# A change to a kernel

A Trainium2 kernel in Tile for eight cores. Each change is traced through the code before it is run; then its result is given, and at the end why.

## The inputs

From the reference program:

~~~python
kernel_name = 'mk_cond_resid_d2_seqx_r2_7f5997'
_drawn_inputs = setup_float32
def setup_float32(seed: int=0):
    np.random.seed(seed)
    _w = jnp.asarray
    def _rec_inputs():
        import jax
        import jax.numpy as jnp
        _rk = jax.random.key(0)
        x = -0.000125 + 0.9999 * jax.random.normal(jax.random.fold_in(_rk, 1), (8, 512, 512), jnp.float32)
        _lenS = 512 - jax.random.randint(jax.random.fold_in(_rk, 7), (8,), 0, max(1, 512 // 4) + 1, jnp.int32)
        _lenS2 = 512 - jax.random.randint(jax.random.fold_in(_rk, 8), (8,), 0, max(1, 512 // 4) + 1, jnp.int32)
        cond_1024 = 0.00513981 + 1.0024 * jax.random.normal(jax.random.fold_in(_rk, 11), (8, 512), jnp.float32)
        return (x, cond_1024)
    x, cond_1024 = _rec_inputs()
    def _L0_cond_setup():
        import jax, jax.numpy as jnp
        import numpy as np
        IN_FEATURES = 512
        OUT_FEATURES = 512
        BATCH = 32
        SEQ = 512
        EPS = 1e-08
        key = jax.random.key(0)
        k1, k2, k3 = jax.random.split(key, 3)
        Efou = jax.random.normal(k1, (BATCH, SEQ, IN_FEATURES), dtype=jnp.float32)
        y = jax.random.normal(k2, (BATCH, IN_FEATURES), dtype=jnp.float32)
        weight = jax.random.normal(k3, (IN_FEATURES, OUT_FEATURES), dtype=jnp.float32)
        return {'Efou': Efou, 'y': y, 'weight': weight}
    _L0_cond_all = _L0_cond_setup()
    _L0_cond_in = {k: v for k, v in _L0_cond_all.items() if k in ('weight',)}
    del _L0_cond_all
    def _L1_cond_setup():
        import jax, jax.numpy as jnp
        import numpy as np
        EPS = 1e-08
        key = jax.random.key(0)
        ks = jax.random.split(key, 8)
        B, S, D, H = (8, 1024, 512, 512)
        scale = 1.0 / np.sqrt(D)
        return {'input_seq': jax.random.normal(ks[0], (B, S, D), dtype=jnp.float32), 'initial_hidden': jax.random.normal(ks[1], (B, H), dtype=jnp.float32), 'W_f': jax.random.normal(ks[2], (H, D), dtype=jnp.float32) * scale, 'b_f': jnp.zeros((H,), dtype=jnp.float32), 'W_i': jax.random.normal(ks[3], (H, D), dtype=jnp.float32) * scale, 'b_i': jnp.zeros((H,), dtype=jnp.float32), 'W_h': jax.random.normal(ks[4], (H, D), dtype=jnp.float32) * scale, 'b_h': jnp.zeros((H,), dtype=jnp.float32)}
    _L1_cond_all = _L1_cond_setup()
    _L1_cond_in = {k: v for k, v in _L1_cond_all.items() if k in ('W_f', 'b_f', 'W_i', 'b_i', 'W_h', 'b_h')}
    del _L1_cond_all
    return {'x': x, 'cond_1024': cond_1024, 'L0_cond_weight': _L0_cond_in['weight'], 'L1_cond_W_f': _L1_cond_in['W_f'], 'L1_cond_b_f': _L1_cond_in['b_f'], 'L1_cond_W_i': _L1_cond_in['W_i'], 'L1_cond_b_i': _L1_cond_in['b_i'], 'L1_cond_W_h': _L1_cond_in['W_h'], 'L1_cond_b_h': _L1_cond_in['b_h']}
def setup_float32(seed=0):
    import zlib
    import numpy as np
    out = dict(_drawn_inputs(seed))
    spreads = {'L1_cond_b_f': (0.0, 0.8), 'L1_cond_b_i': (0.0, 0.8), 'L1_cond_b_h': (0.0, 0.8)}
    factors = {'L1_cond_W_f': 6.228, 'L1_cond_W_i': 7.557, 'L1_cond_W_h': 4.47}
    for name, (base, spread) in spreads.items():
        noise = np.random.default_rng([zlib.crc32(name.encode()), seed]).standard_normal(out[name].shape)
        drawn = base * np.exp(spread * noise) if base else spread * noise
        out[name] = jnp.asarray(drawn.astype(out[name].dtype))
    for name, factor in factors.items():
        out[name] = (out[name] * factor).astype(out[name].dtype)
    return out
def setup_inputs():
    return {k: jnp.asarray(v).astype(jnp.bfloat16) for k, v in setup_float32(0).items()}
~~~

## The kernel

This version passes the check below.

~~~python
import math
from concourse import mybir
import concourse.bass as bass
from concourse.libnrt import (
    PhysicalAddress,
    get_dma_mask_from_physical,
    logical_to_physical_core_id,
)
ACT = mybir.ActivationFunctionType
OP = mybir.AluOpType
ET = mybir.EngineType
BF = mybir.dt.bfloat16
F32 = mybir.dt.float32
F16 = mybir.dt.float16
GATES = ("L1_cond_W_f", "L1_cond_W_i", "L1_cond_W_h")
EPS = 1e-8
BIG = 1e23
SCALE = 2.0**-63
P = 128
S = 512
D = 512
HC = 256
NH = D // HC
CORES = 8
DIE = 4
NT = D // P
INV = (2, 3)
FIRST = range(7)
ORDER = (0, 2, 1, 3)
def input_shard_spec():
    b = ("core_a", "core_b", "hbm")
    gate = (("core_a", "core_b"), "hbm")
    return {"x": (b, None, None), "cond_1024": (b, None), **{w: gate for w in GATES}}
def _target(arm):
    base = arm.logical - arm.logical % CORES
    return [
        logical_to_physical_core_id(base + r, arm.node_id_4, trn_type="TRN2")
        for r in range(CORES)
    ]
def _sem(n, rank):
    return 11 + FIRST.index(n) if n in FIRST and rank >= DIE else 3 + n
def _engines(arm, phys, ranks):
    return sum(bin(get_dma_mask_from_physical(phys[r], phys[0])).count("1") for r in ranks)
def kernel(tc, ins, outs):
    nc = tc.nc
    out = outs[0]
    x, cond, W = ins["x"], ins["cond_1024"], ins["L0_cond_weight"]
    gate_w = [ins[w] for w in GATES]
    gate_b = [ins["L1_cond_b_f"], ins["L1_cond_b_i"], ins["L1_cond_b_h"]]
    V, A, G, T = nc.vector, nc.scalar, nc.gpsimd, nc.tensor
    with (
        tc.sbuf_pool(name="sb", bufs=1) as sb,
        tc.tile_pool(name="ps", bufs=1, space=bass.MemoryType.PSUM) as ps,
    ):
        def t(name, shape, dt=BF):
            return sb.tile(shape, dt, name=name)
        def bank(tag, bufs):
            def make(name, shape=(P, 512), dt=F32):
                return ps.tile(list(shape), dt, name=name, tag=tag, bufs=bufs)
            return make
        atile, gtile = bank("a", 4), bank("g", 4)
        crow = t("crow", [NT, P])
        cbn = t("cbn", [P, 3 * NT])
        gn = t("gn", [P, 3, 2 * P])
        xn = t("xn", [P, 4, D])
        wn = t("wn", [P, 4, D])
        xv = x[0].rearrange("(c p) i -> p c i", p=P)
        wv = W.rearrange("(k p) o -> p k o", p=P)
        nc.sync.dma_start(out=xn[:, 0:2], in_=xv[:, 0:2])
        nc.sync.dma_start(out=crow[:], in_=cond.rearrange("u (k q) -> (u k) q", q=P))
        nc.sync.dma_start(out=xn[:, 2:4], in_=xv[:, 2:4])
        nc.sync.dma_start(out=wn[:, 0:1], in_=wv[:, 0:1])
        for g in range(3):
            nc.sync.dma_start(out=gn[:, g], in_=gate_w[g][:, :])
        for ks in (slice(1, 2), slice(2, 4)):
            nc.sync.dma_start(out=wn[:, ks], in_=wv[:, ks])
        ident = t("ident", [P, P])
        ones = t("ones", [P, 512])
        epsc = t("epsc", [P, 1], F32)
        h0 = t("h0", [P, NT], F32)
        cb = t("cb", [P, 3 * NT], F32)
        nb = t("nb", [P, 3 * NT], F32)
        ys = t("ys", [P, NT], F32)
        mine = [t(f"mine{g}", [P, 2 * P]) for g in range(3)]
        every = [t(f"every{g}", [P, CORES, 2 * P]) for g in range(3)]
        xT = t("xT", [P, 4, S])
        ws = t("ws", [P, 4, D])
        wsq = t("wsq", [P, 4, D])
        dl = t("dl", [P, NT], F32)
        dd = t("dd", [P, NT], F32)
        x1T = t("x1T", [P, 4, S])
        x1m = t("x1m", [P, 2, S])
        dh0 = t("dh0", [P, NT, P])
        pieces = [(hh, st) for hh in range(NH) for st in range(4)]
        big = [t(f"big{n}", [P, CORES, HC]) for n in range(len(pieces))]
        res = [t(f"res{n}", [P, HC]) for n in range(len(pieces))]
        rT = [t(f"rT{st}", [P, D]) for st in range(4)]
        tri = [t(f"tri{hh}", [P, P]) for hh in range(NH)]
        low = t("low", [P, P])
        pre = [t(f"pre{hh}", [P, 2, S + 1], F32) for hh in range(NH)]
        ep = [t(f"ep{hh}", [P, 2, S]) for hh in range(NH)]
        H = [
            dict(
                ab=t(f"ab{n}", [P, 2, S], BF if n in INV else F32),
                q=t(f"q{n}", [P, S]),
                u=t(f"u{n}", [P, S]),
                w=t(f"w{n}", [P, S], F32),
                sF=t(f"sF{n}", [P, 2, S], F32),
                lgF=t(f"lgF{n}", [P, 2, S], F32),
                pre=pre[n // 2][:, n % 2],
                ar=t(f"ar{n}", [P, S], F32),
                ic=t(f"ic{n}", [P, S]),
                cc=t(f"cc{n}", [P, S]),
                er=t(f"er{n}", [P, S]),
                ep=ep[n // 2][:, n % 2],
                rn=t(f"rn{n}", [P, S]),
            )
            for n in range(NT)
        ]
        with (
            tc.collective(
                replica_groups=[list(range(CORES))],
                shared_outs=[b[:] for b in every + big],
                sems=3 + len(pieces) + len(FIRST) + 1,
            ) as cc,
            tc.manual_schedule(engines={ET.PE, ET.Activation, ET.DVE, ET.Pool}),
        ):
            A.preload_act_table_set("natural_log_exp_and_others")
            G.memset(ident[:], 0.0)
            G.affine_select(out=ident[:], in_=ident[:], compare_op=OP.not_equal, fill=1.0, base=0, pattern=[[-1, P]], channel_multiplier=1)
            for g in range(3):
                G.dma_start(out=cbn[:, g * NT : (g + 1) * NT], in_=gate_b[g].rearrange("(k q) -> q k", q=P))
            V.memset(ones[:], 1.0)
            V.memset(epsc[:], EPS)
            for n in range(NT):
                V.memset(H[n]["pre"][:, 0:1], 0.0)
            V.memset(low[:], SCALE)
            all_k = [ones, low]
            for hh in range(NH):
                G.affine_select(out=tri[hh][:], in_=all_k[hh][:, 0:P], compare_op=OP.is_ge, fill=0.0, base=0, pattern=[[1, P]], channel_multiplier=-1)
            warm = atile("warm")
            def warmup(n):
                for _ in range(n):
                    T.matmul(warm[:], ones[:, 0:P], ones[:], start=True, stop=True)
            xp = [gtile(f"xp{k}", (P, 512), BF) for k in range(4)]
            def x_half(k, cs):
                for c in cs:
                    T.transpose(xp[k][:, c * P : (c + 1) * P], xn[:, c, k * P : (k + 1) * P], ident[:])
            mp = []
            def g_turn(g, make):
                mp.append(make(f"mp{g}", (P, 2 * P), BF))
                for k in range(2):
                    T.transpose(mp[g][:, k * P : (k + 1) * P], gn[:, g, k * P : (k + 1) * P], ident[:])
            def share(g, eng):
                eng(mine[g][:], mp[g][:])
                cc.remote_dma_broadcast_einops(every[g][:], mine[g][:], remote_sem=cc.sems[g], repeat="R p f -> S p R f")
            def scaled(k):
                V.tensor_scalar(ws[:, k], wn[:, k], ys[:, k : k + 1], None, OP.mult)
            warmup(4)
            for k in range(4):
                x_half(k, (0, 1))
            ccp = atile("ccp", (P, NT), BF)
            T.transpose(ccp[:], crow[:], ident[0:NT, 0:NT])
            V.tensor_scalar(ys[:], ccp[:], 1.0 / math.sqrt(D), None, OP.mult)
            V.tensor_copy(h0[:], ccp[:])
            x_half(0, (2, 3))
            V.tensor_copy(xT[:, 0, :], xp[0][:])
            g_turn(0, atile)
            share(0, V.tensor_copy)
            for k in (1, 2, 3):
                x_half(k, (2, 3))
            A.activation(ws[:, 0], wn[:, 0], ACT.Identity, scale=ys[:, 0:1])
            V.tensor_copy(xT[:, 1, :], xp[1][:])
            A.copy(xT[:, 2, :], xp[2][:])
            scaled(1)
            A.activation(wsq[:, 1], wn[:, 1], ACT.Square, scale=ys[:, 1:2])
            G.tensor_tensor(wsq[:, 0], ws[:, 0], ws[:, 0], OP.mult)
            x1p = [atile(f"x1p{o}") for o in range(4)]
            def mix(k, o):
                T.matmul(x1p[o][:], ws[:, k, o * P : (o + 1) * P], xT[:, k, :], start=(k == 0), stop=(k == 3))
            for o in range(4):
                mix(0, o)
            g_turn(1, gtile)
            share(1, A.copy)
            A.copy(xT[:, 3, :], xp[3][:])
            for o in range(4):
                mix(1, o)
            for k in (2, 3):
                scaled(k)
            for k in (2, 3):
                V.tensor_tensor(wsq[:, k], ws[:, k], ws[:, k], OP.mult)
            mix(2, 0)
            vps = gtile("vps")
            for q in range(4):
                for v in range(4):
                    T.matmul(vps[:, v : v + 1], wsq[:, q, v * P : (v + 1) * P], ones[:, 0:1], start=(q == 0 and v == 0), stop=(q == 3 and v == 3))
            mix(3, 0)
            for o in (1, 2, 3):
                mix(2, o)
                mix(3, o)
            A.activation(dl[:], vps[:, 0:NT], ACT.Ln, bias=epsc[:])
            A.activation(dd[:], dl[:], ACT.Exp, scale=-0.5)
            for o in (1, 3):
                A.activation(x1m[:, o // 2], x1p[o][:], ACT.Identity, scale=dd[:, o : o + 1])
            G.tensor_tensor(x1T[:, 1], x1m[:, 0], xT[:, 1], OP.add)
            for o in (0, 2):
                V.scalar_tensor_tensor(x1T[:, o], x1p[o][:], dd[:, o : o + 1], xT[:, o], OP.mult, OP.add)
            def gate(p, g, n, ks):
                for k in ks:
                    w = every[g][:, 2 * n + k // 2, (k % 2) * P : (k % 2 + 1) * P]
                    T.matmul(p[:], w, x1T[:, k], start=(k == ORDER[0]), stop=(k == ORDER[-1]))
            def bias(g, n):
                return cb[:, g * NT + n : g * NT + n + 1]
            def sigmoid(p, g, n):
                A.activation(H[n]["ab"][:, g], p[:], ACT.Sigmoid, bias=bias(g, n))
            def sums(n):
                h = H[n]
                V.scalar_tensor_tensor(h["sF"][:, 0], h["ab"][:, 0], EPS, h["ab"][:, 1], OP.add, OP.add)
                V.scalar_tensor_tensor(h["sF"][:, 1], h["sF"][:, 0], EPS, h["ab"][:, 0], OP.mult, OP.add)
            def exps(p, g, n):
                A.activation(H[n]["ab"][:, g], p[:], ACT.Exp, scale=-1.0, bias=nb[:, g * NT + n : g * NT + n + 1])
            def invert(n):
                ab = H[n]["ab"][:]
                V.tensor_scalar(ab, ab, BIG, 1.0, OP.min, OP.add)
            def widen(n):
                V.tensor_scalar(H[n]["u"][:], H[n]["ab"][:, 1], EPS, 1.0, OP.mult, OP.add)
            def product(n):
                V.tensor_tensor(H[n]["q"][:], H[n]["ab"][:, 0], H[n]["u"][:], OP.mult)
            def scale_b(n):
                G.tensor_scalar(H[n]["w"][:], H[n]["ab"][:, 1], 1.0 / EPS, 0.0, OP.mult, OP.add)
            def sum_b(n):
                H[n]["s"] = gtile(f"s{n}")
                T.matmul(H[n]["s"][:], ident[:], H[n]["ab"][:, 1], start=True, stop=False)
            def sum_q(n):
                T.matmul(H[n]["s"][:], ident[:], H[n]["q"][:], start=False, stop=True)
            def sum_F(n):
                G.tensor_tensor(H[n]["sF"][:, 1], H[n]["q"][:], H[n]["w"][:], OP.add)
            def log_s(n):
                A.activation(H[n]["lgF"][:, 0], H[n]["s"][:], ACT.Ln, scale=SCALE)
            def log_F(n):
                A.activation(H[n]["lgF"][:, 1], H[n]["sF"][:, 1], ACT.Ln, scale=EPS * SCALE)
            def logs(n):
                h = H[n]
                A.activation(h["lgF"][:], h["sF"][:], ACT.Ln)
            def prefix(n):
                h = H[n]
                V.tensor_tensor_scan(h["pre"][:, 1:], h["lgF"][:, 1], h["lgF"][:, 0], 0.0, OP.add, OP.subtract)
            def cand(n):
                h = H[n]
                cp = atile(f"cp{n}")
                gate(cp, 2, n, ORDER)
                return cp
            def cand_dve(n, cp, lo=0, hi=S):
                h = H[n]
                V.scalar_tensor_tensor(h["ic"][:, lo:hi], cp[:, lo:hi], bias(2, n), h["ab"][:, 0 if n in INV else 1, lo:hi], OP.add, OP.mult)
            def cand_act(n, cp, lo=0, hi=S):
                A.activation(H[n]["cc"][:, lo:hi], cp[:, lo:hi], ACT.Identity, bias=bias(2, n))
            def cand_pool(n, lo=0, hi=S):
                h = H[n]
                G.tensor_tensor(h["ic"][:, lo:hi], h["cc"][:, lo:hi], h["ab"][:, 0, lo:hi], OP.mult)
            def argument(n, eng, lo=0, hi=S):
                h = H[n]
                eng.tensor_tensor(h["ar"][:, lo:hi], h["pre"][:, lo:hi], h["lgF"][:, 0, lo:hi], OP.add)
            def decay(n, lo=0, hi=S):
                h = H[n]
                A.activation(h["er"][:, lo:hi], h["ar"][:, lo:hi], ACT.Exp, scale=-1.0, bias=h["pre"][:, S : S + 1])
            def weigh(n, lo=0, hi=S):
                h = H[n]
                V.tensor_tensor(h["rn"][:, lo:hi], h["ic"][:, lo:hi], h["er"][:, lo:hi], OP.mult)
            def carry(hh, lo=0, hi=S):
                A.activation(ep[hh][:, :, lo:hi], pre[hh][:, :, 1 + lo : 1 + hi], ACT.Exp)
            ops = {}
            def base(hh, st):
                op = ops[hh, st] = gtile(f"op{hh}{st}", (P, HC))
                for ht in range(2):
                    T.matmul(op[:, ht * P : (ht + 1) * P], x1T[:, 2 * hh + ht, st * P : (st + 1) * P], ident[:], start=(ht == 0), stop=False)
            def carried(hh, st, stop=False):
                op = ops[hh, st]
                for ht in range(2):
                    n = 2 * hh + ht
                    T.matmul(op[:, ht * P : (ht + 1) * P], H[n]["ep"][:, st * P : (st + 1) * P], dh0[:, n], start=False, stop=(stop and ht == 1))
            def head(hh, st):
                base(hh, st)
                carried(hh, st)
            def tail(hh, st, *ks):
                for k in ks or range(st + 1):
                    T.matmul(ops[hh, st][:], (tri[hh] if k == st else all_k[hh])[:, 0:P], rT[k][:, hh * HC : (hh + 1) * HC], start=False, stop=(k == st))
            def send(n):
                for arm in tc.SwitchCoreId([ET.Pool], n=512):
                    if arm.logical % CORES == 0:
                        continue
                    phys = _target(arm)
                    to = PhysicalAddress.from_phys(phys[0], node_id=arm.node_id_4)
                    rank = arm.logical % CORES
                    cc.remote_dma(
                        big[n][:, rank],
                        res[n][:],
                        remote_sem=cc.sems[_sem(n, rank)],
                        local_sem=cc.sems[-1],
                        pid=to.pnc,
                        routing_id=to.rid,
                        dma_engine_mask=get_dma_mask_from_physical(int(arm) % 128, phys[0]),
                    )
                    if n == len(pieces) - 1:
                        cc.wait_inc(
                            cc.sems[-1],
                            len(pieces) * _engines(arm, phys, [rank]),
                            acquire_for_writing=[r[:] for r in res],
                            block_collective=True,
                        )
            rt = {}
            def banks(hh, *groups):
                for sts in groups:
                    bank = atile(f"rt{hh}{sts[0]}", (P, len(sts), HC), BF)
                    for j, st in enumerate(sts):
                        rt[hh, st] = bank[:, j]
            def turn(hh, *sts):
                for ht in range(2):
                    for st in sts:
                        T.transpose(rt[hh, st][:, ht * P : (ht + 1) * P], H[2 * hh + ht]["rn"][:, st * P : (st + 1) * P], ident[:])
            def turned(hh, st, evac):
                evac(rT[st][:, hh * HC : (hh + 1) * HC], rt[hh, st])
            def piece(hh, st, eng):
                n = 4 * hh + st
                eng(res[n][:], ops[hh, st][:])
                send(n)
            def gates(n, fn):
                gp = [gtile(f"gp{n}{g}") for g in range(2)]
                for g in range(2):
                    gate(gp[g], g, n, ORDER)
                    if fn:
                        fn(gp[g], g, n)
                return gp
            gp = [gtile(f"gp0{g}") for g in range(2)]
            for g in range(2):
                cc.wait_inc(cc.sems[g], 16, acquire=[every[g][:]])
                gate(gp[g], g, 0, ORDER[:1])
            g_turn(2, gtile)
            share(2, V.tensor_copy)
            cc.wait_inc(cc.sems[2], 16, acquire=[every[2][:]])
            V.tensor_tensor(x1T[:, 3], x1m[:, 1], xT[:, 3], OP.add)
            for k in ORDER[1:]:
                for g in range(2):
                    gate(gp[g], g, 0, [k])
            V.tensor_copy(cb[:], cbn[:])
            V.tensor_scalar(nb[:], cbn[:], -1.0, None, OP.mult)
            for n in range(NT):
                V.tensor_scalar(dh0[:, n], ident[:], h0[:, n : n + 1], None, OP.mult)
            A.preload_act_table_set("sigmoid_and_others")
            kept = []
            def keep_warm(n):
                kept.append(gtile(f"keep{len(kept)}"))
                for _ in range(n):
                    T.matmul(kept[-1][:], ones[:, 0:P], ones[:], start=True, stop=True)
            for g in range(2):
                sigmoid(gp[g], g, 0)
            sums(0)
            gates(1, sigmoid)
            sums(1)
            A.preload_act_table_set("natural_log_exp_and_others")
            cps = [cand(0)]
            cand_dve(0, cps[0])
            gp = {n: gates(n, None) for n in INV}
            cps += [cand(n) for n in (1, 2)]
            logs(0)
            logs(1)
            prefix(0)
            argument(0, G)
            prefix(1)
            argument(1, G)
            for n in INV:
                for g in range(2):
                    exps(gp[n][g], g, n)
            one, two, three, four, rest = (0, P), (P, 2 * P), (2 * P, 3 * P), (3 * P, S), (2 * P, S)
            copy = V.tensor_copy
            invert(2)
            scale_b(2)
            widen(2)
            product(2)
            sum_F(2)
            sum_b(2)
            decay(0)
            decay(1, *one)
            cand_dve(1, cps[1])
            for n in range(2):
                weigh(n, *one)
            carry(0, *one)
            banks(0, (0, 1), (2, 3))
            turn(0, 0)
            head(0, 0)
            sum_q(2)
            decay(1, P, S)
            carry(0, *two)
            carry(0, *three)
            invert(3)
            scale_b(3)
            turned(0, 0, copy)
            tail(0, 0)
            sum_b(3)
            widen(3)
            for n in range(2):
                weigh(n, P, S)
            piece(0, 0, A.copy)
            product(3)
            sum_F(3)
            turn(0, 1, 2, 3)
            sum_q(3)
            for st in (1, 2, 3):
                turned(0, st, copy)
            log_s(2)
            log_F(2)
            head(0, 1)
            tail(0, 1)
            log_s(3)
            prefix(2)
            head(0, 2)
            tail(0, 2)
            cps.append(cand(3))
            base(0, 3)
            tail(0, 3, 0, 1, 2)
            piece(0, 1, A.copy)
            log_F(3)
            piece(0, 2, A.copy)
            carry(0, *four)
            carried(0, 3)
            tail(0, 3, 3)
            argument(2, G, *one)
            cand_act(2, cps[2], *one)
            cand_pool(2, *one)
            decay(2, *one)
            prefix(3)
            carry(1, *one)
            argument(2, G, *two)
            argument(2, G, *rest)
            argument(3, V, *one)
            cand_dve(3, cps[3], *one)
            decay(3, *one)
            piece(0, 3, A.copy)
            for n in INV:
                weigh(n, *one)
            banks(1, (0,))
            keep_warm(2)
            turn(1, 0)
            head(1, 0)
            keep_warm(1)
            argument(3, V, *two)
            turned(1, 0, copy)
            cand_dve(3, cps[3], *two)
            tail(1, 0)
            cand_act(2, cps[2], P, S)
            cand_pool(2, *two)
            cand_pool(2, *rest)
            keep_warm(1)
            decay(2, *two)
            decay(3, *two)
            for n in INV:
                weigh(n, *two)
            piece(1, 0, A.copy)
            carry(1, *two)
            banks(1, (1,), (2,), (3,))
            turn(1, 1)
            head(1, 1)
            tail(1, 1, 0)
            argument(3, V, *rest)
            turned(1, 1, copy)
            tail(1, 1, 1)
            decay(2, *rest)
            cand_dve(3, cps[3], *rest)
            decay(3, *rest)
            piece(1, 1, A.copy)
            for n in INV:
                weigh(n, *rest)
            carry(1, *rest)
            turn(1, 2, 3)
            turned(1, 2, copy)
            turned(1, 3, A.copy)
            for st in (2, 3):
                head(1, st)
                tail(1, st)
            piece(1, 2, A.copy)
            piece(1, 3, copy)
            for arm in tc.SwitchCoreId([ET.Pool, ET.SP], n=512):
                if arm.logical % CORES:
                    continue
                phys = _target(arm)
                for n, (hh, st) in enumerate(pieces):
                    view = out[:, st * P : (st + 1) * P, hh * HC : (hh + 1) * HC].rearrange("b p o -> p b o")
                    nc.sync.dma_start(out=view[:, 0], in_=res[n][:])
                    for ranks in (range(1, DIE), range(DIE, CORES)) if n in FIRST else (range(1, CORES),):
                        lo, hi = ranks[0], ranks[-1] + 1
                        cc.wait_inc(cc.sems[_sem(n, lo)], _engines(arm, phys, ranks), acquire=[big[n][:, lo:hi]])
                        nc.sync.dma_start(out=view[:, lo:hi], in_=big[n][:, lo:hi])
~~~

## The check

Each version is built for the chip and then run in the instruction-level simulator with its race detector on. The run must end, and the outputs must be finite and agree with the reference within bounds. A version can fail by a data race, a semaphore race, a deadlock, NaN or inf, wrong values, a read of memory that it has not written, or a refusal by the build. The simulator fills memory that was never written with NaN and refuses most reads of bytes that still belong to an earlier tile. Tile gives a tile its slot at its first write; tiles of one tag take their slots in the order in which the code first writes them, while other ready work may be reordered; a deadlock over slots is found when the kernel is built.

## Change 1, to the kernel above

~~~diff
--- before.py
+++ after.py
@@ -74,6 +74,8 @@
             nc.sync.dma_start(out=gn[:, g], in_=gate_w[g][:, :])
         for ks in (slice(1, 2), slice(2, 4)):
             nc.sync.dma_start(out=wn[:, ks], in_=wv[:, ks])
+        for g in range(3):
+            nc.sync.dma_start(out=cbn[:, g * NT : (g + 1) * NT], in_=gate_b[g].rearrange("(k q) -> q k", q=P))
         ident = t("ident", [P, P])
         ones = t("ones", [P, 512])
         epsc = t("epsc", [P, 1], F32)
@@ -128,8 +130,6 @@
             A.preload_act_table_set("natural_log_exp_and_others")
             G.memset(ident[:], 0.0)
             G.affine_select(out=ident[:], in_=ident[:], compare_op=OP.not_equal, fill=1.0, base=0, pattern=[[-1, P]], channel_multiplier=1)
-            for g in range(3):
-                G.dma_start(out=cbn[:, g * NT : (g + 1) * NT], in_=gate_b[g].rearrange("(k q) -> q k", q=P))
             V.memset(ones[:], 1.0)
             V.memset(epsc[:], EPS)
             for n in range(NT):
@@ -242,9 +242,10 @@
             def logs(n):
                 h = H[n]
                 A.activation(h["lgF"][:], h["sF"][:], ACT.Ln)
-            def prefix(n):
-                h = H[n]
-                V.tensor_tensor_scan(h["pre"][:, 1:], h["lgF"][:, 1], h["lgF"][:, 0], 0.0, OP.add, OP.subtract)
+            def prefix(n, lo=0, hi=S):
+                h = H[n]
+                first = h["pre"][:, lo : lo + 1] if lo else 0.0
+                V.tensor_tensor_scan(h["pre"][:, 1 + lo : 1 + hi], h["lgF"][:, 1, lo:hi], h["lgF"][:, 0, lo:hi], first, OP.add, OP.subtract)
             def cand(n):
                 h = H[n]
                 cp = atile(f"cp{n}")
@@ -404,13 +405,14 @@
             product(3)
             sum_F(3)
             turn(0, 1, 2, 3)
-            sum_q(3)
             for st in (1, 2, 3):
                 turned(0, st, copy)
+            head(0, 1)
+            tail(0, 1)
+            sum_q(3)
             log_s(2)
             log_F(2)
-            head(0, 1)
-            tail(0, 1)
+            piece(0, 1, A.copy)
             log_s(3)
             prefix(2)
             head(0, 2)
@@ -418,7 +420,6 @@
             cps.append(cand(3))
             base(0, 3)
             tail(0, 3, 0, 1, 2)
-            piece(0, 1, A.copy)
             log_F(3)
             piece(0, 2, A.copy)
             carry(0, *four)
@@ -426,15 +427,16 @@
             tail(0, 3, 3)
             argument(2, G, *one)
             cand_act(2, cps[2], *one)
+            prefix(3, 0, 2 * P)
+            argument(3, G, *one)
             cand_pool(2, *one)
             decay(2, *one)
-            prefix(3)
-            carry(1, *one)
+            prefix(3, 2 * P, S)
             argument(2, G, *two)
             argument(2, G, *rest)
-            argument(3, V, *one)
             cand_dve(3, cps[3], *one)
             decay(3, *one)
+            carry(1, *one)
             piece(0, 3, A.copy)
             for n in INV:
                 weigh(n, *one)
@@ -471,12 +473,16 @@
             for n in INV:
                 weigh(n, *rest)
             carry(1, *rest)
+            for st in (2, 3):
+                base(1, st)
+                tail(1, st, 0, 1)
             turn(1, 2, 3)
             turned(1, 2, copy)
             turned(1, 3, A.copy)
             for st in (2, 3):
-                head(1, st)
-                tail(1, st)
+                carried(1, st)
+            tail(1, 2, 2)
+            tail(1, 3, 2, 3)
             piece(1, 2, A.copy)
             piece(1, 3, copy)
             for arm in tc.SwitchCoreId([ET.Pool, ET.SP], n=512):
~~~

### Trace

1. The diff, hunk by hunk.
 - Bias loads: three `dma_start` calls into `cbn` move from `G`, inside the schedule, to `nc.sync`, after the `wn` loads. `out` and `in_` are unchanged.
 - `prefix(n, lo, hi)`: the scan may run over a part of `pre`, with a `[P,1]` initial value `pre[:, lo:lo+1]`.
 - First half: `head(0,1)` and `tail(0,1)` come before `sum_q(3)`, and `piece(0,1)` comes before `log_s(3)`. Tag "g" tiles `s3` and `op01` are touched, and send 1.
 - Head 3: `prefix(3)` becomes columns 0:256 and 256:512, `argument(3)` for `one` moves from V to G, and `carry(1,*one)` comes later.
 - End: `base` and `tail(…,0,1)` of pieces (1,2) and (1,3) precede `turn(1,2,3)`; `carried` and the remaining tails follow. Tag "g" tiles `op12` and `op13`.

2. Bias loads. Who writes `cbn` before `V.tensor_copy(cb[:], cbn[:])` and the `nb` line? The three sync transfers write columns 0:4, 4:8 and 8:12, so all 12 are covered under the same name, ahead of the readers in the trace, and Tile derives the wait. `setup_inputs` makes every input bfloat16 and `cbn` is BF, so there is no cast, which the Trainium skill's DMA page ties to the GpSimd queue. The slowest dim is 128 on both sides, so 16 engines are used. Each transfer has 512 two-byte runs, 32 per engine plus the completion one, far below 65,535. Do the removed Pool transfers carry a wait anyone else used? No `wait_inc` names them. Closed.

3. `prefix` in parts. With `lo=0`, `first` is 0.0 and the output is `pre[:, 1:257]` from `lgF` columns 0:256. With `lo=256`, `first` is `pre[:, 256:257]`, the output is `pre[:, 257:513]`, and the inputs are columns 256:512. All runs have 256 elements, and index 512 is the last of the S+1 = 513 columns.
 Is column 256 the right seed? The first part's element 255 goes to 1+255 = 256, so the seed is the last running sum. `prefix(2)` keeps the defaults and is the old instruction.

4. Is the pointer seed legal and fresh? It is F32 in SBUF on the same 128 partitions as the inputs. The vector-engine skill page lists `tensor_tensor_scan` among instructions whose pointer scalar takes part in the start-partition comparison, so a pointer scalar is a known operand; all start at partition 0. That page also warns that a DVE scalar written by the preceding DVE instruction is read stale without a semaphore. Here both scans are back to back on V. The write and read are of one tracked tile, `pre[1]`, and Tile generates the semaphores for RAW dependencies through tile access history. `manual_schedule` fixes order; the passing code already relies on tracked same-engine chains there (`invert`, `widen`, `product`). Nothing printed opts out of tracking. Closed by tracking.

5. Readers of `pre` for n=3. `argument(3, G, *one)` stands after the first part and reads `pre[:, 0:128]`: column 0 from the `V.memset`, columns 1 to 127 from the first scan. It reads `lgF[:,0,0:128]` from `log_s(3)`, earlier. Both are SBUF fp32, so Pool may read them. `decay(3,*one)` needs `pre[:, 512]`; `prefix(3, 2 * P, S)` stands before it. `carry(1,*one)` reads columns 1:129 of both halves, written by `prefix(2)` and the first part. The second scan writes 257:513, apart from what Pool reads at that time. Later `argument(3,V,*two)` and `*rest` read up to column 511, written by then.

6. Slots of tag "g", four banks. First writes in order, from gp20 on: gp20, gp21, gp30, gp31, s2, op00, s3, op01, op02, op03, keep0, op10, keep1, keep2, op11, op12, op13. Does the diff alter this list? `s3` is first written by `sum_b(3)`, which still precedes `head(0,1)`, and `op12`, `op13` still come in that order after `op11`. The list is the same.
 At `op01`, live tiles may be s2, op00 and s3: three, leaving the fourth bank from gp31, freed by `exps` earlier on ACT. At `op02`, s2 goes after `log_s(2)`, or op00 after `piece(0,0)`.

7. Can moving `sum_q(3)` close a cycle? PE: `head(0,1)`, `tail(0,1)`, `sum_q(3)`, `head(0,2)`. `tail(0,1)` waits for `turned(0,1,copy)` on V, which follows `product(3)` and the transposes already issued. `carried(0,1)` needs `carry(0,*two)`, earlier on ACT. `sum_q(3)` needs `product(3)`. ACT: `log_s(2)` needs `sum_q(2)`; `log_F(2)` needs Pool's `sum_F(2)`; `piece(0,1)` needs `tail(0,1)`; `log_s(3)` needs `sum_q(3)`. Pool: `sum_F(3)` precedes send 1, so `log_F(3)` is not behind a send that waits on it. Every wait points backwards.
 The open group in `s3` lies in another bank than `op01`, so the start flag of `op01` leaves its bits alone.

8. Middle stretch. Pool: `argument(2,one)`, `argument(3,one)`, `cand_pool(2,one)`. V: `prefix(2)`, `prefix(3)` part one, part two, `cand_dve(3,one)`, `weigh`. ACT: `cand_act(2,one)`, `decay(2,one)`, `decay(3,one)`, `carry(1,one)`, `piece(0,3)`. `argument(3,one)` waits only for V's first scan, which waits only for ACT's `log_F(3)`, issued before. `head(1,0)` on PE needs `carry(1,one)`, and `piece(0,3)` needs `tail(0,3,3)`, both already ahead in their queues. No cycle.

9. The end. At `base(1,2)` and `base(1,3)` two banks are needed while op11 may be live. op10 is drained by `piece(1,0)`, and the keep tiles end with their matmuls. ACT issues `piece(1,0)` and `piece(1,1)` before this and neither waits for pieces 2 or 3. Closed.
 Flags: `base` starts at ht 0; `tail(1,2,0,1)` uses `all_k[1]` with `k == st` false, so no stop. `carried(1,2)` adds; `tail(1,2,2)` uses `tri[1]` and stops. For st=3: terms 0, 1, then `carried`, then 2 with `low`, then 3 with `tri` and stop. Each term appears once: 0,1,2 and 0,1,2,3.
 Are `rT[0]` and `rT[1]` columns 256:512 written? `turned(1,0)` and `turned(1,1)` come earlier. `rT[2]` and `rT[3]` are read only after `turned(1,2)` and `turned(1,3)`. `carried` reads `ep` columns 256:512, filled by `carry(1,*rest)`. Two groups are open in separate banks. fp32 addition order changes only by rounding.

10. Tag "a": first writes keep their order (rt pair, cp3, rt10 to rt13), and no reader of those tiles moves on its engine past a needed slot. Closed.

11. Sends. Order on Pool stays 0, 1, 2, 3, and so on; each piece has its own `big[n]` and shares no arrival semaphore with another piece, and `res[n]` is written once. The counts on `cc.sems[-1]` are the same. An earlier send 1 changes no count.

12. Weighing. No fault was found. The riskiest new access is the second scan's seed `pre[:, 256:257]`, written immediately before on the same engine; the tracked write `pre[:, 1 + lo : 1 + hi]` of the first part supplies it and Tile orders it. The forecast is a pass, with residual doubt on the builder's handling of the AP initial value.

Verdict before the run: it passes the check (chance of passing: 88 in 100).

### Result

The version passed the check.

## Why change 1 passed

A near version read memory that it had not written, or went out of bounds:

~~~text
concourse.bass_interp.WorkerFailure: Worker process crashed during simulation: 1 (exit code 1), 2 (exit code 1), 3 (exit code 1), 4 (exit code 1), 5 (exit code 1), 6 (exit code 1), 7 (exit code 1), 8 (exit code 1)
Worker 1 raised RuntimeError: Attempt to read data for sbuf tensor rT1_155 (id: 49) accessed memory that's uninitialized
(The other workers' errors are in this exception's `raised`, and on stderr.)
~~~

From that version to this one:

~~~diff
--- before.py
+++ after.py
@@ -406,9 +406,9 @@
             sum_F(3)
             turn(0, 1, 2, 3)
+            for st in (1, 2, 3):
+                turned(0, st, copy)
             head(0, 1)
             tail(0, 1)
             sum_q(3)
-            for st in (1, 2, 3):
-                turned(0, st, copy)
             log_s(2)
             log_F(2)
~~~

The easiest place to break is the move of `head(0, 1)` and `tail(0, 1)` ahead of `sum_q(3)`. `tail(0, 1)` runs `k` over 0 and 1: it multiplies `all_k[0]` with `rT[0][:, 0:256]` and `tri[0]` with `rT[1][:, 0:256]`. The first block comes from the earlier `turned(0, 0, copy)`. The second has one writer, `turned(0, 1, copy)`, in the loop `for st in (1, 2, 3)`. Here that loop still stands above `head(0, 1)`, so the read follows the write in traced order and Tile makes PE wait for V's copy.

The near version put the loop below `sum_q(3)`, after the tail. No write of `rT[1]` had been traced when its read was, so nothing could make PE wait; the later copy only has to follow the read. The message names `rT1_155` as uninitialized. It does not name the reader, but `tail(0, 1)` at `k == 1` is the only read of `rT[1]` that the near version traces above the write of the columns it reads. `rT[0]`, already filled, is not the tensor that worker 1 reports.

The deciding rule comes from the code's order, Tile's dependency tracking and the message: a dependency on a write exists only if the write is traced before the read. The kernel before the change had the same order, with the loop above the head and tail. A simulator pass does not settle the chip; that is not run.

The trace in hindsight. The forecast was right. Step 7 held the deciding fact, "`tail(0,1)` waits for `turned(0,1,copy)` on V", but used it only against a cycle and did not ask whether the first write of `rT[1][:, 0:256]` is traced before the read. Step 9 asked that question for columns 256:512 only. Step 12 placed the greatest risk in the scan's seed instead.

Step 8 is incomplete in "which waits only for ACT's `log_F(3)`": the first scan also reads `lgF[:, 0]`, written by `log_s(3)`. That is earlier on ACT, whose queue is in order, so the wait for `log_F(3)` covers it and the conclusion stands. The other counts hold on recount. The pass settles step 12's doubt about the seed for the build and simulator. No second fault was named.

To carry over. When matmuls that accumulate from a staging tile move earlier past a copy loop, find the copy that first writes each slice they read and check that it is still traced above them; Tile cannot make a read wait for a write that comes later in the code.
